# Group-norm plus attention kernel: tidying the semaphore waits in the Q/K evacuation and in the output-staging step

A Trainium2 kernel in raw Bass, reviewed for correctness before it was run.

## The reference

~~~python
import numpy as np
import jax
import jax.numpy as jnp
def _softmax(x, axis=-1):
    return jax.nn.softmax(x, axis=axis)
def _gelu(x):
    return jax.nn.gelu(x, approximate=True)
def _silu(x):
    return jax.nn.silu(x)
def _sigmoid(x):
    return jax.nn.sigmoid(x)
def _layernorm(x, axis=-1, eps=1e-5):
    m = jnp.mean(x, axis=axis, keepdims=True)
    v = jnp.var(x, axis=axis, keepdims=True)
    return (x - m) / jnp.sqrt(v + eps)
def _scatter_add(tgt, idx, src, axis=0):
    return tgt.at[idx].add(src)
def _segment_sum(src, seg, n):
    return jax.ops.segment_sum(src, seg, n)
kernel_name = 'mk_conv_seq_d1_conv_nchw512_372756'
def setup_inputs(seed: int = 0):
    np.random.seed(seed)
    _w = jnp.asarray
    def _rec_inputs():
        import jax
        import jax.numpy as jnp
        _gk = jax.random.key(seed)
        x = 7.22e-05 + 1 * jax.random.normal(jax.random.fold_in(_gk, 1), (16, 512, 32, 32), jnp.float32)
        return x
    x = _rec_inputs()
    def _L0_conv_setup():
        import jax, jax.numpy as jnp
        import numpy as np
        NUM_GROUPS = 32
        EPS = 1e-06
        NUM_HEADS = 8
        def group_norm32(x, gamma, beta):
            b, c, h, w = x.shape
            xf = x.astype(jnp.float32).reshape(b, NUM_GROUPS, -1)
            mean = xf.mean(axis=-1, keepdims=True)
            var = xf.var(axis=-1, keepdims=True)
            xn = ((xf - mean) * jax.lax.rsqrt(var + EPS)).reshape(b, c, h, w)
            xn = xn * gamma[None, :, None, None] + beta[None, :, None, None]
            return xn.astype(x.dtype)
        key = jax.random.key(seed)
        ks = jax.random.split(key, 4)
        b, c, h, w = (16, 512, 32, 32)
        x = jax.random.normal(ks[0], (b, c, h, w), dtype=jnp.float32)
        w_qkv = jax.random.normal(ks[1], (3 * c, c), dtype=jnp.float32) * (1.0 / np.sqrt(c))
        b_qkv = jnp.zeros((3 * c,), dtype=jnp.float32)
        w_proj = jax.random.normal(ks[2], (c, c), dtype=jnp.float32) * (1.0 / np.sqrt(c))
        b_proj = jnp.zeros((c,), dtype=jnp.float32)
        gamma = jnp.ones((c,), dtype=jnp.float32)
        beta = jnp.zeros((c,), dtype=jnp.float32)
        return {'x': x, 'w_qkv': w_qkv, 'b_qkv': b_qkv, 'w_proj': w_proj, 'b_proj': b_proj, 'gamma': gamma, 'beta': beta}
    _L0_conv_all = _L0_conv_setup()
    _L0_conv_in = {k: v for k, v in _L0_conv_all.items() if k in ('w_qkv', 'b_qkv', 'w_proj', 'b_proj', 'gamma', 'beta', )}
    del _L0_conv_all
    return {
        "x": x,
        "L0_conv_w_qkv": _L0_conv_in["w_qkv"],
        "L0_conv_b_qkv": _L0_conv_in["b_qkv"],
        "L0_conv_w_proj": _L0_conv_in["w_proj"],
        "L0_conv_b_proj": _L0_conv_in["b_proj"],
        "L0_conv_gamma": _L0_conv_in["gamma"],
        "L0_conv_beta": _L0_conv_in["beta"],
    }
def reference(x, L0_conv_w_qkv, L0_conv_b_qkv, L0_conv_w_proj, L0_conv_b_proj, L0_conv_gamma, L0_conv_beta):
    import jax
    import jax.numpy as jnp
    def _L0_conv_ref(x, w_qkv, b_qkv, w_proj, b_proj, gamma, beta):
        import jax, jax.numpy as jnp
        import numpy as np
        NUM_GROUPS = 32
        EPS = 1e-06
        NUM_HEADS = 8
        def group_norm32(x, gamma, beta):
            b, c, h, w = x.shape
            xf = x.astype(jnp.float32).reshape(b, NUM_GROUPS, -1)
            mean = xf.mean(axis=-1, keepdims=True)
            var = xf.var(axis=-1, keepdims=True)
            xn = ((xf - mean) * jax.lax.rsqrt(var + EPS)).reshape(b, c, h, w)
            xn = xn * gamma[None, :, None, None] + beta[None, :, None, None]
            return xn.astype(x.dtype)
        b, c, h, w = x.shape
        H = NUM_HEADS
        d = c // H
        n = h * w
        x_norm = group_norm32(x, gamma, beta)
        qkv = jnp.einsum('oc,bchw->bohw', w_qkv, x_norm) + b_qkv[None, :, None, None]
        q, k, v = jnp.split(qkv, 3, axis=1)
        q = q.reshape(b, H, d, n)
        k = k.reshape(b, H, d, n)
        v = v.reshape(b, H, d, n)
        scale = d ** (-0.5)
        attn = jnp.einsum('bhdn,bhdm->bhnm', q, k) * scale
        attn = jax.nn.softmax(attn, axis=-1)
        out = jnp.einsum('bhnm,bhdm->bhdn', attn, v).reshape(b, c, h, w)
        proj = jnp.einsum('oc,bchw->bohw', w_proj, out) + b_proj[None, :, None, None]
        return x + proj
    def _gn(v, G=32, eps=1e-5):
        B_, C_, H_, W_ = v.shape
        g = v.reshape(B_, G, C_ // G, H_, W_)
        m = jnp.mean(g, axis=(2, 3, 4), keepdims=True)
        s = jnp.var(g, axis=(2, 3, 4), keepdims=True)
        return ((g - m) / jnp.sqrt(s + eps)).reshape(v.shape)
    def _ln_c(v, eps=1e-6):
        m = jnp.mean(v, axis=1, keepdims=True)
        s = jnp.var(v, axis=1, keepdims=True)
        return (v - m) / jnp.sqrt(s + eps)
    def _ln_t(v, eps=1e-5):
        m = jnp.mean(v, axis=-1, keepdims=True)
        s = jnp.var(v, axis=-1, keepdims=True)
        return (v - m) / jnp.sqrt(s + eps)
    def _to_tokens(v):
        B_, C_, H_, W_ = v.shape
        return v.reshape(B_, C_, H_ * W_).transpose(0, 2, 1)
    def _from_tokens(t, like):
        B_, C_, H_, W_ = like.shape
        return t.transpose(0, 2, 1).reshape(B_, C_, H_, W_)
    x = _L0_conv_ref(x, L0_conv_w_qkv, L0_conv_b_qkv, L0_conv_w_proj, L0_conv_b_proj, L0_conv_gamma, L0_conv_beta)
    return x
_drawn_inputs = setup_inputs
def setup_inputs(seed=0):
    import zlib
    import numpy as np
    out = dict(_drawn_inputs(seed))
    spreads = {'L0_conv_b_qkv': (0.0, 0.1),
     'L0_conv_b_proj': (0.0, 0.1),
     'L0_conv_gamma': (1.0, 0.2),
     'L0_conv_beta': (0.0, 0.1)}
    factors = {}
    for name, (base, spread) in spreads.items():
        noise = np.random.default_rng([zlib.crc32(name.encode()), seed]).standard_normal(out[name].shape)
        drawn = base * np.exp(spread * noise) if base else spread * noise
        out[name] = jnp.asarray(drawn.astype(out[name].dtype))
    for name, factor in factors.items():
        out[name] = (out[name] * factor).astype(out[name].dtype)
    return out
~~~

## The kernel before

This version passed the check below.

Parts that the change does not touch are left out, as marked.

~~~python
import math
from contextlib import ExitStack
import concourse.bass as bass
from concourse import mybir
F32 = mybir.dt.float32
F32R = mybir.dt.float32r
F16 = mybir.dt.float16
BF16 = mybir.dt.bfloat16
ALU = mybir.AluOpType
ACT = mybir.ActivationFunctionType
AX = mybir.AxisListType
P = 128
BANK = 512
HEADS = 8
GROUPS = 32
EPS = 1e-6
W_UNIT = 256.0
X_UNIT = 32.0
V_UNIT = 1.0 / 256.0
P_UNIT = 16.0
def groupnorm_attention(
    nc: bass.Bass,
# ... lines 23 to 30 left out
):
    BATCH, C, HI, WI = x.shape
    N = HI * WI
    D = C // HEADS
    CT = C // P
    NT = N // P
    HALVES = N // BANK
    GSIZE = C // GROUPS
    PAIRS = HEADS // 2
    HSTEPS = HALVES * NT
    PSTEPS = 2 * HSTEPS
    STEPS = HEADS * HSTEPS
    WT = 4 * CT
# ... lines 44 to 48 left out
    with ExitStack() as ctx:
        def sb(name, shape, dt):
            return ctx.enter_context(nc.sbuf_tensor(name, shape, dt))
        def sem(name):
            return ctx.enter_context(nc.semaphore(name))
# ... lines 54 to 61 left out
        VW = 2 * D + 1
        vb = sb("vb", [P, 2, NT, 2, VW], F16)
        RING = 4
# ... lines 65 to 98 left out
        def bank(name):
            return ctx.enter_context(nc.psum_tensor(name, [P, BANK], F32))
        S = [bank("S0"), bank("S1")]
        M = [bank("M0"), bank("M1")]
        O = [bank("O0"), bank("O1")]
        G = [bank("G0"), bank("G1")]
# ... lines 105 to 118 left out
        xs_done, xhi_done, xh_ready = sem("xs_done"), sem("xhi_done"), sem("xh_ready")
        qk_mm, qk_evac, k_hi, qk_split, q_lo = (
            sem(n) for n in ("qk_mm", "qk_evac", "k_hi", "qk_split", "q_lo"))
        v_mm, v_hi, v_ready = sem("v_mm"), sem("v_hi"), sem("v_ready")
        max_mm, reduced, mx_neg, mx_hi, mx_cast, mx_tr, mx_ready = (
# ... lines 124 to 128 left out
        y_mm, y_evac = sem("y_mm"), sem("y_evac")
        y_stored = [sem("y_stored0"), sem("y_stored1")]
        TILE_ORDER = [*range(2 * CT, 3 * CT), *range(2 * CT), *range(3 * CT, 4 * CT)]
        def counts(eng, b):
# ... lines 133 to 144 left out
        QK_STEPS = 3
        OT_AT = 4 * QK_STEPS
        V_AT = OT_AT + HALVES
        Y_AT = V_AT + NT
        MX_TR_AT = NT + 1
        block = ctx.enter_context(nc.Block())
        @block.sync
        def _(sp):
            sp.dma_start(gamma_r, gamma.rearrange("(a c) -> a c", a=1).broadcast_to([P, C])).then_inc(s_row, 16)
            sp.dma_start(beta_r, beta.rearrange("(a c) -> a c", a=1).broadcast_to([P, C])).then_inc(s_row, 16)
            sp.dma_start(bload[:, 0:3 * CT], b_qkv.rearrange("(t p) -> p t", p=P),
                         allow_slow_non_contiguous=True).then_inc(s_row, 16)
            sp.dma_start(bload[:, 3 * CT:WT], b_proj.rearrange("(t p) -> p t", p=P),
                         allow_slow_non_contiguous=True).then_inc(s_row, 16)
            def load_w(i):
                t = TILE_ORDER[i]
                if i >= 4:
                    sp.wait_ge(s_wg, 2 * (i - 4) + 2)
                src = wqkv_d[t] if t < 3 * CT else wproj_d[t - 3 * CT]
                sp.dma_start(w_nat[:, i % 4, :], src).then_inc(s_w[i % 4], 16)
            for i in range(4):
# ... lines 166 to 170 left out
            def store(at, last_b):
                for t in range(CT):
                    wait(sp, y_evac, at(2 * CT, -2 * CT + 2 * t + 2))
                    sp.dma_start(out_d[last_b, t], yb[:, t % 2, :]).then_inc(y_stored[t % 2], 16)
            def batch(b, first=False, last=False):
                at = counts(sp, b)
                if not first:
                    store(at, b - 1)
                if not last:
                    for t in range(CT):
                        wait(sp, res_copied, at(CT, t + 1))
                        sp.dma_start(xin[:, t, :], x_d[b + 1, t]).then_inc(x_loaded[t], 16)
            batch(0, first=True)
            with sp.Fori(1, BATCH - 1) as b:
                batch(b)
            batch(BATCH - 1, last=True)
            store(counts(sp, BATCH), BATCH - 1)
            for i in range(2):
                sp.wait_ge(y_stored[i], 16 * BATCH * CT // 2)
        @block.tensor
        def _(pe):
            def mean_matmul(at, n):
                wait(pe, stats_done, at(1, n + 1))
                nc.tensor.matmul(M[1][:, 0:CT], gmat[:, :], mv[:, :, 0], start=True, stop=True).then_inc(mean_mm, 1)
            def var_matmul(at, n):
                wait(pe, dev_done, at(1, n + 1))
                nc.tensor.matmul(M[1][:, 0:CT], gmat[:, :], gn[:, VARC, :], start=True, stop=True).then_inc(var_mm, 1)
            def project_qk(at, pair, group, part, parts=QK_STEPS):
                col = (pair % PAIRS + PAIRS * (group // 2)) * P
# ... lines 200 to 218 left out
            def max_tiles(at, head, t):
                par, hd = head // 2 % 2, head % 2
                for half in range(HALVES):
                    wait(pe, reduced, at(STEPS, HSTEPS * head + 2 * t + half - 1))
                    nc.tensor.matmul(M[half][:, :], qk[:, par, hd, Q1, t * P:(t + 1) * P],
                                     qk[:, par, hd, K1, half * BANK:(half + 1) * BANK],
                                     start=True, stop=True).then_inc(max_mm, 1)
            def max_transpose(at, head):
                row = 0 if head % 2 else D
                wait(pe, mx_cast, at(HEADS, head + 1))
                dst = M[0][row:row + 2 * NT, 0:P // 2].bitcast(BF16)
                nc.tensor.transpose(dst, mxp[:, :], identb[:, :]).then_inc(mx_tr, 1)
            def scores(at, s):
# ... lines 232 to 236 left out
                q, k = slice(half * BANK, (half + 1) * BANK), slice(mt * P, (mt + 1) * P)
                nc.tensor.matmul(S[s % 2][:, :], qk[:, par, hd, K1, k], qk[:, par, hd, Q1, q], start=True, stop=False)
                nc.tensor.matmul(S[s % 2][:, :], qk[:, par, hd, K2, k], qk[:, par, hd, Q2, q],
                                 start=False, stop=True).then_inc(scores_mm, 1)
            def values(at, s):
                head, u = s // HSTEPS, s % HSTEPS
# ... lines 243 to 246 left out
                for j in range(4):
# ... lines 248 to 250 left out
                    nc.tensor.matmul(o, hi, vb[:, par, mt, hd, 0:D + 1],
                                     start=(mt == 0 and j == 0), stop=False, skip_group_check=True)
                    nc.tensor.matmul(o[:, 0:D], hi, vb[:, par, mt, hd, D + 1:VW],
                                     start=False, stop=False, skip_group_check=True)
                    mm = nc.tensor.matmul(o, plo[:, s % RING, cols], vb[:, par, mt, hd, 0:D + 1],
                                          start=False, stop=(mt == NT - 1), skip_group_check=True)
                mm.then_inc(pv_mm, 1)
            def transpose_outputs(at, pair, half):
# ... lines 259 to 273 left out
            for i in range(WT):
                if i == CT:
                    pe.wait_ge(s_diag, 1)
                    for j in range(2 * CT):
                        mm = nc.tensor.matmul(M[j // CT][:, (j % CT) * P:(j % CT + 1) * P], ones32[:, :],
                                              diag[:, j, :], start=True, stop=True)
                    mm.then_inc(s_rows, 1)
                pe.wait_ge(s_wlo, i + 1)
# ... lines 282 to 302 left out
            pe.wait_ge(qk_split, 4)
            pe.wait_ge(q_lo, 2)
            pe.wait_ge(var_read, 1)
            for t in range(NT):
# ... lines 307 to 309 left out
            scores(at, 1)
            def batch(b, first=False, last=False):
                at = counts(pe, b)
                for p in range(PAIRS):
                    has_next = not (last and p == PAIRS - 1)
                    has_prev = not (first and p == 0)
                    for t in range(PSTEPS):
                        s = PSTEPS * p + t
                        head, u = s // HSTEPS, s % HSTEPS
                        more = has_next or head < HEADS - 1
                        if s + 2 < STEPS or not last:
                            scores(at, s + 2)
                        if t == 0:
                            wait(pe, v_ready, at(2 * PAIRS, 2 * p + 2))
                        if u == 0 and more:
                            if (head + 1) % 2 == 0:
                                wait(pe, qk_split, at(4 * PAIRS, 4 * (p + 1) + 4))
                                wait(pe, q_lo, at(2 * PAIRS, 2 * (p + 1) + 2))
                            if p == 2 and t == HSTEPS and not last:
                                wait(pe, var_read, at(1, 2))
# ... lines 330 to 333 left out
                        if t < OT_AT and has_next:
                            group, part = t // QK_STEPS, t % QK_STEPS
                            if part == 0:
                                if group >= 2:
                                    wait(pe, qk_evac, at(4 * PAIRS, 4 * (p + 1) + group - 1))
                                elif p == 1 and not first:
                                    wait(pe, y_evac, at(2 * CT, -1 + group))
                                else:
                                    wait(pe, v_ready, at(2 * PAIRS, 2 * p + group + 1))
                                if group == 0 and p == PAIRS - 1:
                                    wait(pe, xh_ready, at(CT, 2 * CT))
                            project_qk(at, p + 1, group, part)
                        if OT_AT <= t < V_AT and has_prev:
                            half = t - OT_AT
                            if has_next:
                                wait(pe, qk_evac, at(4 * PAIRS, 4 * (p + 1) + 3 + half))
                            else:
                                wait(pe, v_ready, at(2 * PAIRS, 2 * p + half + 1))
                            transpose_outputs(at, p - 1, half)
                        if V_AT <= t < Y_AT and has_next:
                            mt = t - V_AT
                            if mt % 4 == 0:
                                if has_prev:
                                    wait(pe, ot_ready, at(2 * PAIRS, 2 * (p - 1) + mt // 4 + 1))
                                else:
                                    wait(pe, qk_evac, at(4 * PAIRS, 4 * (p + 1) + 3 + mt // 4))
                            project_v(at, p + 1, mt)
                        if Y_AT <= t < Y_AT + 2 * CT and p == 0 and not first:
                            i = t - Y_AT
                            if i < 2:
                                wait(pe, v_ready, at(2 * PAIRS, 2 + i + 1))
                            else:
                                wait(pe, y_evac, at(2 * CT, -2 * CT + i - 1))
                            if i < 2:
                                wait(pe, ot_ready, at(2 * PAIRS, 0))
                            project_out(i)
                        if p == 2 and t == NT + 2 and not last:
                            wait(pe, reduced, at(STEPS, HSTEPS * (head + 1) + HSTEPS))
                            mean_matmul(at, 1)
                        if p == 2 and t == NT + 5 and not last:
                            var_matmul(at, 1)
                        values(at, s)
            batch(0, first=True)
            with pe.Fori(1, BATCH - 1) as b:
                batch(b)
            batch(BATCH - 1, last=True)
            at = counts(pe, BATCH)
            for half in range(HALVES):
                pe.wait_ge(ot_ready, 2 * PAIRS * BATCH - 4 + half + 1)
                transpose_outputs(at, -1, half)
            for i in range(2 * CT):
                if i < 2:
                    pe.wait_ge(ot_ready, 2 * PAIRS * BATCH)
                else:
                    pe.wait_ge(y_evac, 2 * CT * (BATCH - 1) + i - 1)
                project_out(i)
        @block.scalar
        def _(act):
            def evac_qk(at, pair, group):
                t = pair % PAIRS + PAIRS * (group // 2)
                n = 4 * pair + group
                wait(act, qk_mm, at(4 * PAIRS, n + 1))
                wait(act, qk_split, at(4 * PAIRS, n - 1))
                if group < 2:
                    wait(act, q_lo, at(2 * PAIRS, 2 * pair - (0 if group == 0 else 0)))
                else:
                    wait(act, q_lo, at(2 * PAIRS, 2 * pair + group - 1))
                nc.scalar.activation(qk32[:, group % 2, :], G[group % 2][:, :], ACT.Identity,
                                     bias=bias[:, t:t + 1], scale=osc[:, t:t + 1]).then_inc(qk_evac, 1)
            def evac_v(at, pair, i):
                wait(act, v_mm, at(2 * PAIRS, 2 * pair + i + 1))
                wait(act, pv_mm, at(STEPS, PSTEPS * (pair - 1)))
                dst = vb[:, pair % 2, 4 * i:4 * i + 4, :, 0:D]
                src = G[i][:, :].rearrange("p (m h d) -> p m h d", m=4, h=2)
                nc.scalar.mul(dst, src, V_UNIT).then_inc(v_hi, 1)
            def evac_ot(at, pair, half):
                wait(act, ot_mm, at(2 * PAIRS, 2 * pair + half + 1))
                if pair == 0:
                    wait(act, y_mm, at(2 * CT, 0))
                nc.scalar.copy(oT[:, 0, pair % PAIRS, half * BANK:(half + 1) * BANK], G[half][:, :]).then_inc(ot_hi, 1)
            for i in range(WT):
                t = TILE_ORDER[i]
                act.wait_ge(s_wg, 2 * i + 1)
                if i >= 1:
                    act.wait_ge(s_n2, i)
                nc.scalar.activation(scrap2, xs[:, i % 2, 0:C], ACT.Square, accum_out=n2[:, t:t + 1]).then_inc(s_n2, 1)
                act.wait_ge(s_f, i + 1)
                if i >= 2:
                    act.wait_ge(s_wlo, i - 1)
                nc.scalar.activation(w_scaled[:, i % 2, :], xs[:, i % 2, 0:C], ACT.Copy,
                                     scale=fsc[:, t:t + 1]).then_inc(s_wsc, 1)
                act.wait_ge(s_wsc, i + 1)
                if i >= RING:
                    act.wait_ge(s_wtr, i - RING + 1)
                nc.scalar.copy(phi[:, i % RING, :], w_scaled[:, i % 2, :]).then_inc(s_whi, 1)
                act.wait_ge(s_wtr, i + 1)
                src = S[i % 2][:, 0:C // 2].bitcast(F16).rearrange("p (k n) -> p k n", k=CT)
                nc.scalar.copy(wT[:, 0, :, t * P:(t + 1) * P], src).then_inc(s_wtev_hi, 1)
            at = counts(act, 0)
            for group in range(4):
                evac_qk(at, 0, group)
            evac_v(at, 0, 0)
            evac_v(at, 0, 1)
            def batch(b, first=False, last=False):
                at = counts(act, b)
                for p in range(PAIRS):
                    has_next = not (last and p == PAIRS - 1)
                    has_prev = not (first and p == 0)
                    for t in range(PSTEPS):
                        s = PSTEPS * p + t
                        wait(act, scores_mm, at(STEPS, s + 1))
                        wait(act, pv_mm, at(STEPS, s + 1 - RING))
                        for dst in (phi, p32):
                            e = nc.scalar.activation(dst[:, s % RING, :], S[s % 2][:, :], ACT.Exp,
                                                     bias=math.log(P_UNIT), scale=float(D) ** -0.5)
                        e.then_inc(exp_done, 1)
                        f = t - 2
                        if 0 <= f < OT_AT and f % QK_STEPS == QK_STEPS - 1 and has_next:
                            evac_qk(at, p + 1, f // QK_STEPS)
                        if OT_AT <= f < V_AT and has_prev:
                            evac_ot(at, p - 1, f - OT_AT)
                        if f in (V_AT + 3, V_AT + 7) and has_next:
                            evac_v(at, p + 1, (f - V_AT) // 4)
            batch(0, first=True)
            with act.Fori(1, BATCH - 1) as b:
                batch(b)
            batch(BATCH - 1, last=True)
            at = counts(act, BATCH)
            evac_ot(at, -1, 0)
            evac_ot(at, -1, 1)
        @block.vector
        def _(dve):
# ... lines 466 to 470 left out
            LINKS = 8
# ... lines 472 to 509 left out
            def normalise(at, n, t):
                if t < 2:
                    wait(dve, y_stored[t], at(32, 32 * (n - 1)))
                wait(dve, xh_ready, at(CT, CT * n + t - 1))
                nc.vector.tensor_scalar(xs[:, t % 2, :], xin[:, t, :], gn[:, GMEAN, t:t + 1], gn[:, RSTD, t:t + 1],
# ... lines 515 to 519 left out
            def split_qk(at, pair, group):
# ... lines 521 to 525 left out
                a, b = qk32[0:D, half, :], qk32[D:P, half, :]
                if group < 2:
                    nc.vector.tensor_copy(qk[0:D, par, 0, Q1, cols], a)
                    nc.vector.tensor_copy(qk[D:P, par, 0, Q1, cols], a)
                    nc.vector.tensor_copy(qk[0:D, par, 1, Q1, cols], b)
                    nc.vector.tensor_copy(qk[D:P, par, 1, Q1, cols], b).then_inc(qk_split, 1)
                else:
                    nc.vector.tensor_copy(qk[0:D, par, 0, K1, cols], a)
                    nc.vector.tensor_copy(qk[0:D, par, 0, K2, cols], a)
                    nc.vector.tensor_copy(qk[D:P, par, 1, K1, cols], b)
                    nc.vector.tensor_copy(qk[D:P, par, 1, K2, cols], b).then_inc(k_hi, 1)
                    wait(dve, k_hi, at(2 * PAIRS, 2 * pair + half + 1))
                    nc.vector.tensor_tensor(qk[D:P, par, 0, K1, cols], a, qk[0:D, par, 0, K1, cols].bitcast(F32),
                                            ALU.subtract)
                    nc.vector.tensor_tensor(qk[0:D, par, 1, K1, cols], b, qk[D:P, par, 1, K1, cols].bitcast(F32),
                                            ALU.subtract).then_inc(qk_split, 1)
            def split_v(at, pair, i):
                wait(dve, v_hi, at(2 * PAIRS, 2 * pair + i + 1))
                v = vb[:, pair % 2, 4 * i:4 * i + 4, :, :].rearrange("p m h c -> p (m h) c")
                src = G[i][:, :].rearrange("p (m d) -> p m d", d=D)
                nc.vector.scalar_tensor_tensor(out=v[:, :, D + 1:VW], in0=src, scalar=V_UNIT, in1=v[:, :, 0:D],
                                               op0=ALU.mult, op1=ALU.subtract).then_inc(v_ready, 1)
            def split_ot(at, pair, half):
                cols = slice(half * BANK, (half + 1) * BANK)
                wait(dve, ot_hi, at(2 * PAIRS, 2 * pair + half + 1))
                nc.vector.tensor_tensor(oT[:, 1, pair % PAIRS, cols], G[half][:, :], oT[:, 0, pair % PAIRS, cols],
                                        ALU.subtract).then_inc(ot_ready, 1)
            def reduce_tiles(at, head, t):
                if t == 0:
                    wait(dve, mx_neg, at(HEADS, head))
                for half in range(HALVES):
                    wait(dve, max_mm, at(STEPS, HSTEPS * head + 2 * t + half + 1))
                    nc.vector.reduce_max(mx2[:, t, half:half + 1], M[half][:, :], AX.X).then_inc(reduced, 1)
            def cast_maxima(at, head):
                wait(dve, reduced, at(STEPS, HSTEPS * head + HSTEPS))
                wait(dve, mx_tr, at(HEADS, head))
                nc.vector.tensor_reduce(nmx[:, :], mx2[:, :, :], AX.X, ALU.max, negate=True).then_inc(mx_neg, 1)
                wait(dve, mx_neg, at(HEADS, head + 1))
                nc.vector.tensor_copy(mxp[:, 0:NT], nmx[:, :]).then_inc(mx_hi, 1)
                wait(dve, mx_hi, at(HEADS, head + 1))
                nc.vector.tensor_tensor(mxp[:, NT:2 * NT], nmx[:, :], mxp[:, 0:NT], ALU.subtract).then_inc(mx_cast, 1)
            def place_maxima(at, head):
                par, hd = head // 2 % 2, head % 2
                row = 0 if hd else D
                wait(dve, mx_tr, at(HEADS, head + 1))
                src = M[0][row:row + 2 * NT, 0:P // 2].bitcast(BF16).unsqueeze(1).broadcast_to([2 * NT, NT, P])
                dst = qk[row:row + 2 * NT, par, hd, Q2, :].rearrange("p (t n) -> p t n", n=P)
                nc.vector.tensor_tensor(dst, src, mask[row:row + 2 * NT, :].unsqueeze(2).broadcast_to([2 * NT, NT, P]), ALU.mult).then_inc(mx_ready, 1)
            def outputs(at, head, half):
                par, hd = head // 2 % 2, head % 2
                n = 2 * head + half
                o = O[half][:, 0:4 * (D + 1)].rearrange("p (j c) -> p j c", c=D + 1)
                wait(dve, pv_mm, at(STEPS, NT * (n + 1)))
                wait(dve, o_evac, at(2 * HEADS, n))
                nc.vector.reciprocal(rec[:, :], o[:, :, D]).then_inc(o_rec, 1)
                wait(dve, o_rec, at(2 * HEADS, n + 1))
                wait(dve, ot_mm, at(2 * PAIRS, 2 * (head // 2 - 1)))
                nc.vector.tensor_tensor(on[:, par, 4 * half:4 * half + 4, hd * D:(hd + 1) * D], o[:, :, 0:D],
                                        rec[:, :].unsqueeze(2).broadcast_to([P, 4, D]), ALU.mult).then_inc(o_evac, 1)
            def finish(at, i):
                t, half = i // 2, i % 2
                cols = slice(half * BANK, (half + 1) * BANK)
                wait(dve, y_mm, at(2 * CT, -2 * CT + i + 1))
                if i == 0:
                    wait(dve, xh_ready, at(CT, 0))
                wait(dve, y_stored[t % 2], at(32, -32 + 16 * (t // 2)))
                nc.vector.scalar_tensor_tensor(out=yb[:, t % 2, cols], in0=G[half][:, :],
                                               scalar=osc[:, 3 * CT + t:3 * CT + t + 1], in1=xres[:, t, cols],
                                               op0=ALU.mult, op1=ALU.add).then_inc(y_evac, 1)
            def keep_residual(at, t):
                wait(dve, y_evac, at(2 * CT, 0))
                nc.vector.tensor_scalar(xres[:, t, :], xin[:, t, :], bias[:, 3 * CT + t:3 * CT + t + 1], None,
                                        ALU.add).then_inc(res_copied, 1)
            dve.wait_ge(s_row, 64)
            for i in range(WT):
                t = TILE_ORDER[i]
                row, brow = (gamma_r, beta_r) if t < 3 * CT else (vnorm_r, vbias_r)
                dve.wait_ge(s_w[i % 4], 16 * (i // 4 + 1))
                if i >= 2:
                    dve.wait_ge(s_wsc, i - 1)
                if i == 3 * CT:
                    dve.wait_ge(s_rowcp, 1)
                nc.vector.tensor_tensor(xs[:, i % 2, 0:C], w_nat[:, i % 4, :], row, ALU.mult).then_inc(s_wg, 1)
                dve.wait_ge(s_wg, 2 * i + 1)
                nc.vector.tensor_tensor_reduce(out=scrap, in0=w_nat[:, i % 4, :], in1=brow, scale=1.0, scalar=0.0,
                                               op0=ALU.mult, op1=ALU.add, accum_out=bsum[:, t:t + 1]).then_inc(s_wg, 1)
                dve.wait_ge(s_wg, 2 * i + 2)
                link(nc.vector.tensor_tensor(bias[:, t:t + 1], bsum[:, t:t + 1], bload[:, t:t + 1], ALU.add))
                dve.wait_ge(s_pow, i + 1)
                nc.vector.tensor_scalar(fsc[:, t:t + 1], rsc[:, t:t + 1], 1e15, W_UNIT, ALU.min, ALU.mult).then_inc(s_f, 1)
                dve.wait_ge(s_f, i + 1)
                link(nc.vector.reciprocal(rsc[:, t:t + 1], fsc[:, t:t + 1]))
                link(nc.vector.tensor_scalar(osc[:, t:t + 1], rsc[:, t:t + 1], 1.0 / X_UNIT, None, ALU.mult))
                if 2 * CT <= t < 3 * CT:
                    link(nc.vector.tensor_scalar(vsc[:, t - 2 * CT:t - 2 * CT + 1], rsc[:, t:t + 1],
                                                 W_UNIT, None, ALU.mult))
                if i == CT - 1:
                    dve.wait_ge(s_const, 1)
                    for j in range(2 * CT):
                        col = vsc[:, j:j + 1] if j < CT else bias[:, CT + j:CT + j + 1]
                        last = nc.vector.tensor_scalar(diag[:, j, :], ident32[:, :], col, None, ALU.mult)
                    last.then_inc(s_diag, 1)
                if i == CT:
                    dve.wait_ge(s_rows, 1)
                    nc.vector.tensor_copy(vnorm_r, M[0][:, :])
                    nc.vector.tensor_copy(vbias_r, M[1][:, :]).then_inc(s_rowcp, 1)
                dve.wait_ge(s_whi, i + 1)
                if i >= RING:
                    dve.wait_ge(s_wtr, i - RING + 1)
                nc.vector.tensor_tensor(plo[:, i % RING, :], w_scaled[:, i % 2, :], phi[:, i % RING, :],
                                        ALU.subtract).then_inc(s_wlo, 1)
                dve.wait_ge(s_wtr, i + 1)
                src = G[i % 2][:, 0:C // 2].bitcast(F16).rearrange("p (k n) -> p k n", k=CT)
                nc.vector.tensor_copy(wT[:, 1, :, t * P:(t + 1) * P], src).then_inc(s_wtev_lo, 1)
            at = counts(dve, 0)
            group_stats(at, 0)
            group_deviation(at, 0)
            group_rstd(at, 0)
            dve.wait_ge(s_wlo, WT)
            dve.wait_ge(s_wsc, WT)
            for t in range(CT):
                normalise(at, 0, t)
            for group in range(4):
                split_qk(at, 0, group)
            split_v(at, 0, 0)
            split_v(at, 0, 1)
            for t in range(NT):
                reduce_tiles(at, 0, t)
            cast_maxima(at, 0)
            place_maxima(at, 0)
            def batch(b, first=False, last=False):
                at = counts(dve, b)
                for p in range(PAIRS):
                    has_next = not (last and p == PAIRS - 1)
                    has_prev = not (first and p == 0)
                    for t in range(PSTEPS):
                        s = PSTEPS * p + t
                        head, u = s // HSTEPS, s % HSTEPS
                        more = has_next or head < HEADS - 1
                        if s % NT == 0 and (s > 0 or not first):
                            outputs(at, (s // NT - 1) // 2, (s // NT - 1) % 2)
                        if u < NT and more:
                            reduce_tiles(at, head + 1, u)
                        if u == NT and more:
                            cast_maxima(at, head + 1)
                        if u == NT + 1 and more:
                            place_maxima(at, head + 1)
                        f = t - 2
                        if 0 <= f < OT_AT and f % QK_STEPS == QK_STEPS - 1 and has_next:
                            split_qk(at, p + 1, f // QK_STEPS)
                        if OT_AT <= f < V_AT and has_prev:
                            split_ot(at, p - 1, f - OT_AT)
                        if f in (V_AT + 3, V_AT + 7) and has_next:
                            split_v(at, p + 1, (f - V_AT) // 4)
                        if Y_AT <= t - 1 < Y_AT + 2 * CT and p == 0 and not first:
                            finish(at, t - 1 - Y_AT)
                        if p == 1 and NT + 2 <= t < NT + 2 + CT:
                            keep_residual(at, t - NT - 2)
                        if not last:
                            if p == 1 and t == PSTEPS - NT:
                                group_stats(at, 1)
                            if p == 2 and t == NT + 3:
                                group_deviation(at, 1)
                            if p == 2 and t == NT + 6:
                                group_rstd(at, 1)
                            if p == 2 and t in (Y_AT + 1, Y_AT + 3, Y_AT + 5, Y_AT + 7):
                                if t == Y_AT + 1:
                                    wait(dve, v_mm, at(2 * PAIRS, 2 * PAIRS))
                                normalise(at, 1, (t - Y_AT - 1) // 2)
            batch(0, first=True)
            with dve.Fori(1, BATCH - 1) as b:
                batch(b)
            batch(BATCH - 1, last=True)
            at = counts(dve, BATCH)
            outputs(at, -1, 1)
            split_ot(at, -1, 0)
            split_ot(at, -1, 1)
            for i in range(2 * CT):
                finish(at, i)
        @block.gpsimd
        def _(pool):
            made = [0]
            def then(ins):
                made[0] += 1
                ins.then_inc(s_made, 1)
                pool.wait_ge(s_made, made[0])
            def constant(tile, value):
                then(nc.gpsimd.memset(tile, value))
            def select(tile, op, fill, base, pattern, mult):
                then(nc.gpsimd.affine_select(out=tile, in_=tile, compare_op=op, fill=fill, base=base,
                                             pattern=pattern, channel_multiplier=mult))
            for ident in (ident32, ident16, identb):
                constant(ident[:, :], 0.0)
                select(ident[:, :], ALU.not_equal, 1.0, 0, [[-1, P]], 1)
            constant(ones32[:, :], 1.0)
            constant(gmat[:, :], 1.0 / GSIZE)
            gm = gmat[:, :].rearrange("p (g e) -> p g e", e=GSIZE)
            select(gm, ALU.is_ge, 0.0, 0, [[-GSIZE, P // GSIZE], [0, GSIZE]], 1)
            select(gm, ALU.is_ge, 0.0, GSIZE - 1, [[GSIZE, P // GSIZE], [0, GSIZE]], -1)
            constant(mask[:, :], 0.0)
            for first_row in (0, NT, D, D + NT):
                select(mask[:, :], ALU.not_equal, 1.0, -first_row, [[-1, NT]], 1)
            for par in range(2):
                for hd, rows in ((0, slice(D, P)), (1, slice(0, D))):
                    constant(qk[rows, par, hd, K2, :].bitcast(F32), 1.0)
                    constant(qk[rows, par, hd, Q2, :].bitcast(F32), 0.0)
            constant(vb[:, :, :, :, D:D + 1], 1.0)
            nc.gpsimd.memset(halfs[:, :], -0.5).then_inc(s_const, 1)
            pool.wait_ge(s_const, 1)
            def split_q(at, pair, group):
                par, cols = pair % 2, slice(group * BANK, (group + 1) * BANK)
                wait(pool, qk_split, at(4 * PAIRS, 4 * pair + group + 1))
                nc.gpsimd.tensor_tensor(qk[0:D, par, 0, Q2, cols], qk32[0:D, group, :],
                                        qk[0:D, par, 0, Q1, cols].bitcast(F32), ALU.subtract)
                nc.gpsimd.tensor_tensor(qk[D:P, par, 1, Q2, cols], qk32[D:P, group, :],
                                        qk[D:P, par, 1, Q1, cols].bitcast(F32), ALU.subtract).then_inc(q_lo, 1)
            for i in range(WT):
                t = TILE_ORDER[i]
                pool.wait_ge(s_n2, i + 1)
                nc.gpsimd.tensor_tensor(rsc[:, t:t + 1], n2[:, t:t + 1], halfs[:, 0:1], ALU.pow).then_inc(s_pow, 1)
            def power(at, n):
                wait(pool, var_read, at(1, n + 1))
                nc.gpsimd.tensor_tensor(gn[:, RS0, :], gn[:, VAR, :], halfs[:, :], ALU.pow).then_inc(powered, 1)
            at = counts(pool, 0)
            power(at, 0)
            split_q(at, 0, 0)
            split_q(at, 0, 1)
            pool.wait_ge(q_lo, 2)
            def batch(b, first=False, last=False):
                at = counts(pool, b)
                for p in range(PAIRS):
                    has_next = not (last and p == PAIRS - 1)
                    for t in range(PSTEPS):
                        s = PSTEPS * p + t
                        wait(pool, exp_done, at(STEPS, s + 1))
                        nc.gpsimd.tensor_tensor(plo[:, s % RING, :], p32[:, s % RING, :], phi[:, s % RING, :],
                                                ALU.subtract).then_inc(plo_done, 1)
                        f = t - 2
                        if p == 2 and t == NT + 6 and not last:
                            power(at, 1)
                        if has_next and f in (QK_STEPS - 1, 2 * QK_STEPS - 1):
                            wait(pool, plo_done, at(STEPS, s + 1))
                            split_q(at, p + 1, f // QK_STEPS)
                            wait(pool, q_lo, at(2 * PAIRS, 2 * (p + 1) + f // QK_STEPS + 1))
            batch(0, first=True)
            with pool.Fori(1, BATCH - 1) as b:
                batch(b)
            batch(BATCH - 1, last=True)
_INS = ["x", "L0_conv_w_qkv", "L0_conv_b_qkv", "L0_conv_w_proj", "L0_conv_b_proj", "L0_conv_gamma", "L0_conv_beta"]
def kernel(**inputs):
# ... lines 776 to 778 left out
    from concourse.bass_utils import run_bass_kernel_spmd as _run
    nc = _bacc.Bacc("TRN2", target_bir_lowering=False, num_devices=1)
    arrays, args = {}, []
    for name in _INS:
        a = _np.ascontiguousarray(inputs[name])
        arrays[f"in_{name}_dram"] = a
        args.append(nc.dram_tensor(f"in_{name}_dram", a.shape, _mybir.dt.from_np(a.dtype), kind="ExternalInput").ap())
    shape = _np.asarray(inputs["x"]).shape
    args.append(nc.dram_tensor("out_0_dram", shape, _mybir.dt.float32, kind="ExternalOutput").ap())
# ... lines 788 to 791 left out
~~~

## The change

The change simplifies waits in a hand-synchronised kernel without changing its arithmetic or schedule. The Q/K evacuation on the Scalar engine gets one formula for its wait on `q_lo` in place of a two-way branch. In `finish`, the wait for the earlier store of `yb` is issued for the first two channel tiles only after the batch loop. Inside the loop, `normalise` has already waited for the same store count one batch earlier on the same engine.

~~~diff
--- before.py
+++ after.py
@@ -393,12 +393,9 @@
                 t = pair % PAIRS + PAIRS * (group // 2)
                 n = 4 * pair + group
                 wait(act, qk_mm, at(4 * PAIRS, n + 1))
                 wait(act, qk_split, at(4 * PAIRS, n - 1))
-                if group < 2:
-                    wait(act, q_lo, at(2 * PAIRS, 2 * pair - (0 if group == 0 else 0)))
-                else:
-                    wait(act, q_lo, at(2 * PAIRS, 2 * pair + group - 1))
+                wait(act, q_lo, at(2 * PAIRS, 2 * pair + max(0, group - 1)))
                 nc.scalar.activation(qk32[:, group % 2, :], G[group % 2][:, :], ACT.Identity,
                                      bias=bias[:, t:t + 1], scale=osc[:, t:t + 1]).then_inc(qk_evac, 1)
             def evac_v(at, pair, i):
                 wait(act, v_mm, at(2 * PAIRS, 2 * pair + i + 1))
@@ -581,15 +578,16 @@
                 wait(dve, o_rec, at(2 * HEADS, n + 1))
                 wait(dve, ot_mm, at(2 * PAIRS, 2 * (head // 2 - 1)))
                 nc.vector.tensor_tensor(on[:, par, 4 * half:4 * half + 4, hd * D:(hd + 1) * D], o[:, :, 0:D],
                                         rec[:, :].unsqueeze(2).broadcast_to([P, 4, D]), ALU.mult).then_inc(o_evac, 1)
-            def finish(at, i):
+            def finish(at, i, ends=False):
                 t, half = i // 2, i % 2
                 cols = slice(half * BANK, (half + 1) * BANK)
                 wait(dve, y_mm, at(2 * CT, -2 * CT + i + 1))
                 if i == 0:
                     wait(dve, xh_ready, at(CT, 0))
-                wait(dve, y_stored[t % 2], at(32, -32 + 16 * (t // 2)))
+                if t >= 2 or ends:
+                    wait(dve, y_stored[t % 2], at(32, -16 if t >= 2 else -32))
                 nc.vector.scalar_tensor_tensor(out=yb[:, t % 2, cols], in0=G[half][:, :],
                                                scalar=osc[:, 3 * CT + t:3 * CT + t + 1], in1=xres[:, t, cols],
                                                op0=ALU.mult, op1=ALU.add).then_inc(y_evac, 1)
             def keep_residual(at, t):
@@ -700,9 +698,9 @@
             outputs(at, -1, 1)
             split_ot(at, -1, 0)
             split_ot(at, -1, 1)
             for i in range(2 * CT):
-                finish(at, i)
+                finish(at, i, ends=True)
         @block.gpsimd
         def _(pool):
             made = [0]
             def then(ins):
~~~

## The check

The check is the build for the chip, then a run in the instruction-level simulator with its race detector on. The run must end, and the outputs must be finite and agree with the reference within bounds. The ways it can end:

A. it passes
B. a data race: two accesses to the same memory (SBUF, PSUM or DRAM) that nothing orders, a PSUM bank conflict among them
C. a semaphore race: a wait that different increments can meet, or an increment or clear that is not ordered with a wait and can change what the wait sees
D. deadlock or hang: instructions wait on each other for ever, whether the build finds the cycle, the simulator stops, or the run times out
E. NaN or inf turns up in an output or on the way
F. wrong values: finite, but they differ from the reference by more than the check allows
G. a read of memory that was never written or still holds another tile's data, or an access out of bounds
H. the build refuses the kernel: no space, an operand or instruction that the hardware rules do not allow, or a check of the builder such as low-precision accumulation
I. the chip stops the program with an error

## The review, before the run

`counts` and `wait` are not shown. Their uses fit `at(per, off)` = `per * b + off`, and the review reads them so. Sizes are BATCH 16, CT 4, NT 8, PSTEPS 32 and Y_AT 22.

**`evac_qk`, wait on `q_lo`.** The old offsets for groups 0 to 3 were 0, 0, 1, 2 above `2 * pair`. The new `max(0, group - 1)` gives 0, 0, 1, 2. The values are identical, so reuse of `qk32[:, group % 2, :]` after the Pool's `split_q` is ordered as before.

**`finish`, tiles 2 and 3.** The old offset `-32 + 16 * (t // 2)` was -16, and the new one is -16. In batch b this means `y_stored` reaches 32b-16, so tile t-2 of the same round has been stored. Nothing changes here.

**`finish`, tiles 0 and 1 in the loop.** This place deserves the least trust, because a wait is really removed.
- The writer is DVE, into `yb[:, t % 2, cols]`. The earlier reader is SP's store of tile 2 or 3 from the previous round, still possibly in flight.
- Each round adds 32 to each of the two semaphores. The old wait in batch b was therefore 32(b-1).
- `normalise(at, 1, t)` for t = 0 and 1 runs in batch b-1, at p == 2 and t = 23 and 25. It executes `wait(dve, y_stored[t], at(32, 32 * (n - 1)))` with n = 1, which is 32(b-1).
- That is the same semaphore and the same value on the same engine, earlier in program order. Every later DVE write follows it.

**Trips of the loop.**
- Batch 0 has no `finish`, since the call needs `not first`.
- Batch 1 needs count 0, which is trivial.
- Batches 2 to 14 are covered by `normalise` of the preceding batch.
- Batch 15 needs 448, and `normalise` in batch 14 (`not last`) waited for 448.
- Batch 15 runs no `normalise`, so the tail has no cover of its own. The tail passes `ends=True` and waits for 512-32 = 480 for tiles 0 and 1, then 496 for tiles 2 and 3. Both match the old code.

**Semaphore increments.** Stores of tiles 0 and 2 share `y_stored[0]`. The DMA page of the Trainium skill (DMA: Bandwidth & Descriptors) warns that two in-flight DMAs on one semaphore can satisfy a wait early.
- The tile 2 store needs `y_evac` from `finish` i = 5, which follows the wait for tile 0's store.
- The next round's tile 0 store needs `y_evac` from i = 1. That follows `normalise`'s wait for the full 32b on DVE.
- The same chain holds for `y_stored[1]` through `normalise` with t = 1. Only one store per semaphore is in flight, and its increments stay ordered.

**Sharing of `xs` and `yb`.** The wait in `normalise` suggests that they share storage. `finish` still waits for `xh_ready` at i = 0. It also waits for `y_mm`, whose PE stream earlier waited for `xh_ready` at `at(CT, 2 * CT)`. Neither is touched.

**Deadlock.** One wait is dropped and none is added or raised. The tail waits target stores that SP issues in `batch(BATCH - 1, last=True)` and the final `store`. No new cycle arises.

**PSUM.** `G[half]` is still read after `wait(dve, y_mm, ...)`, and PE still waits for `y_evac` before reuse. No bank ordering went through the removed wait.

**Build and Python.** The conditional argument parses as `at(32, (-16 if t >= 2 else -32))`. The loop call uses the default `ends=False`. Shapes, dtypes, operands and numerics are unchanged from a version that passed.

Chances: A 95%, B 2%, C 1%, D 0.5%, E 0.2%, F 0.5%, G 0.3%, H 0.4%, I 0.1%.

Forecast: A

## The result

The version passed the check.

## An earlier try

An earlier version of this change failed with a data race:

~~~text
RaceCondition: Single-core race (core 0)
WRITE(xs) without proper synchronization with prior op READ(xs) that updates y_stored0 to 480, but this WRITE only waited on y_stored0 >= 464. The prior op is SDMA packets on HWDGE queue of SP (qSPDynamicHW) engines 0,1,2,3,4,5,6,7,8,9,10,11,12,13,14,15 (#142 on engine 0).
Prior Instruction I-178 :  SP DMACopy wait:S[y_evac]>=118 out=[dt.float32@out_0_dram_set+7602176:[[1024, 128], [1, 1024]]] in=[dt.float32@xs_set:[[2048, 128], [1, 1024]]] queue=qSPDynamicHW mode=Copy oob_is_err=True cce_op=AluOpType.bypass single_packet=False ant_dge_precooked=True  update:S[y_stored0]+=16
Current Instruction I-15154 : DVE TensorScalarPtr wait:S[xh_ready]>=64 out=[dt.float32@xs_set:[[2048, 128], [1, 512]]] in=[dt.float32@G0_set:[[512, 128], [1, 512]], dt.float32@osc_set+12:[[16, 128], [1, 1]], dt.float32@xres_set:[[4096, 128], [1, 512]]] op0=AluOpType.mult reverse0=False op1=AluOpType.add reverse1=False apply_transpose=False is_tensor_scalar_addr=False is_scalar_tensor_tensor=True is_tensor_tensor_scan=False negate_second_output=False  update:S[y_evac]++1
~~~

From that version to this one:

~~~diff
--- before.py
+++ after.py
@@ -573,26 +573,26 @@
                 n = 2 * head + half
                 o = O[half][:, 0:4 * (D + 1)].rearrange("p (j c) -> p j c", c=D + 1)
                 wait(dve, pv_mm, at(STEPS, NT * (n + 1)))
                 wait(dve, o_evac, at(2 * HEADS, n))
                 nc.vector.reciprocal(rec[:, :], o[:, :, D]).then_inc(o_rec, 1)
                 wait(dve, o_rec, at(2 * HEADS, n + 1))
                 wait(dve, ot_mm, at(2 * PAIRS, 2 * (head // 2 - 1)))
                 nc.vector.tensor_tensor(on[:, par, 4 * half:4 * half + 4, hd * D:(hd + 1) * D], o[:, :, 0:D],
                                         rec[:, :].unsqueeze(2).broadcast_to([P, 4, D]), ALU.mult).then_inc(o_evac, 1)
-            def finish(at, i):
+            def finish(at, i, ends=False):
                 t, half = i // 2, i % 2
                 cols = slice(half * BANK, (half + 1) * BANK)
                 wait(dve, y_mm, at(2 * CT, -2 * CT + i + 1))
                 if i == 0:
                     wait(dve, xh_ready, at(CT, 0))
-                if t >= 2:
-                    wait(dve, y_stored[t % 2], at(32, -16))
+                if t >= 2 or ends:
+                    wait(dve, y_stored[t % 2], at(32, -16 if t >= 2 else -32))
                 nc.vector.scalar_tensor_tensor(out=yb[:, t % 2, cols], in0=G[half][:, :],
                                                scalar=osc[:, 3 * CT + t:3 * CT + t + 1], in1=xres[:, t, cols],
                                                op0=ALU.mult, op1=ALU.add).then_inc(y_evac, 1)
             def keep_residual(at, t):
                 wait(dve, y_evac, at(2 * CT, 0))
                 nc.vector.tensor_scalar(xres[:, t, :], xin[:, t, :], bias[:, 3 * CT + t:3 * CT + t + 1], None,
                                         ALU.add).then_inc(res_copied, 1)
             dve.wait_ge(s_row, 64)
             for i in range(WT):
@@ -693,19 +693,19 @@
             batch(0, first=True)
             with dve.Fori(1, BATCH - 1) as b:
                 batch(b)
             batch(BATCH - 1, last=True)
             at = counts(dve, BATCH)
             outputs(at, -1, 1)
             split_ot(at, -1, 0)
             split_ot(at, -1, 1)
             for i in range(2 * CT):
-                finish(at, i)
+                finish(at, i, ends=True)
         @block.gpsimd
         def _(pool):
             made = [0]
             def then(ins):
                 made[0] += 1
                 ins.then_inc(s_made, 1)
                 pool.wait_ge(s_made, made[0])
             def constant(tile, value):
                 then(nc.gpsimd.memset(tile, value))
~~~

## Which parts matter

Each of these was run through the same check:

- the change without its part at lines 397 to 400 (from `if group < 2:`) of the kernel before: passed the check
- the change without its part at lines 591 to 591 (from `wait(dve, y_stored[t % 2], at(32, -32 + 16 * (t // 2)))`) of the kernel before: passed the check

## Why

The risky place is the wait removed from `finish` for tiles 0 and 1 inside the batch loop. The race report calls the `finish` output `xs`, so `yb` and `xs` are the same storage. The write to `yb[:, t % 2, cols]` must therefore follow the previous round's store from that slot.

Counts, per `y_stored` semaphore: two stores a round, 16 each, so 32 a round.
- In batch b, the first `finish` writes need `y_stored[t]` at 32(b-1). The old line `at(32, -32 + 16 * (t // 2))` gave that for `t` below 2.
- `normalise(at, 1, t)` runs on the same engine in batch b-1, at p == 2 and t = 23 and 25 for tiles 0 and 1. Its line `wait(dve, y_stored[t], at(32, 32 * (n - 1)))` with n = 1 also gives 32(b-1).
- The semaphore, value and engine are the same, and the wait comes earlier in program order. The loop wait was redundant for batches 1 to 15; batch 15 needs 448, which batch 14 waited for.

The tail breaks that pattern. `batch(BATCH - 1, last=True)` skips `normalise`, so nothing in batch 15 waits for 480.

The earlier try removed the wait in the tail too, and its report shows the gap. The store waits for `y_evac` 118 = 8*14 + 6 and writes at offset 7602176 = 14.5 * 524288, so it is tile 2 of batch 14. It raises `y_stored0` to 480.

The late write waits for `xh_ready` 64 = 4*16 and uses `osc_set+12`, so it is tile 0 of the tail. DVE had seen only 464 = 32*15 - 16, from the tile 2 wait in batch 15. The present version passes `ends=True` and waits for 32*16 - 32 = 480 there. Between those two versions only `finish` and its tail call changed.

Tiles 2 and 3 keep `at(32, -16)`, the old value. The single `q_lo` formula gives 0, 0, 1, 2 above `2 * pair`, the same as the branch it replaced.

The runs with one part left out both passed. Restoring the old loop wait or the old `q_lo` branch changes no verdict, as expected when one is redundant and the other equal.

Not settled: the definitions of `counts` and `wait` are left out, although the reported values 118, 64 and 464 fit `per * b + off`. The report names only slot 0. Slot 1 in the tail has the same arithmetic, but a version with only that wait missing was not run. Weakening the wait in `normalise`, which the loop now relies on, was also not run.

## On a chip

No chip run is shown. The loop relies on an earlier wait on the same in-order engine, and each `y_stored` semaphore has at most one store in flight by the code's waits; the Trainium skill's page "DMA: Bandwidth & Descriptors" says that only the full count of 16 shows a transfer has landed, so the argument should carry over. Timing and real overlap on a chip remain open.

## The review in hindsight

The forecast was right. The deciding step was the trip table, above all "Batch 15 runs no `normalise`, so the tail has no cover of its own" with the value 480. The earlier try failed at exactly that value, having seen only 464. The equality of the loop wait with the one in `normalise` was also counted rather than assumed, and the suspicion that `xs` and `yb` share storage is confirmed by the report.

One step was looser than the rest. On semaphore increments the review wrote "That follows `normalise`'s wait for the full 32b on DVE" as if it covered every next round. For b = 15 no `normalise` runs. There the tail's own wait for 480 keeps the last round's tile 0 store behind batch 14's tile 2 store. The conclusion stands, but that paragraph should have named `ends=True`.

## What to carry to other kernels

When a wait is dropped as redundant, find what covers it, for example a wait as here: same semaphore, at least the same value, same engine, earlier in program order. Then check that this cover runs on every trip, with special care for the first trip, the peeled last trip and the code after the loop. Here the cover was missing only in the tail, and the earlier try raced there by one store's 16 counts. A helper called both inside and after a loop may need different waits in the two places.
